# A change to a kernel

A Trainium2 kernel in Tile for eight cores. Each change is traced through the code before it is run; then its result is given, and at the end why.

## The inputs

From the reference program:

~~~python
kernel_name = 'mk_sandwich_d1_jaxref_r4_8b3aa0'
~~~

The reference program's inputs, by name, type and shape, before any split over the cores:

~~~text
L0_attn_x: bfloat16 [4, 1024, 256]
L0_attn_Wq: bfloat16 [256, 256]
L0_attn_bq: bfloat16 [256]
L0_attn_Wk: bfloat16 [256, 256]
L0_attn_bk: bfloat16 [256]
L0_attn_Wv: bfloat16 [256, 256]
L0_attn_bv: bfloat16 [256]
L0_attn_Wp: bfloat16 [256, 256]
L0_attn_bp: bfloat16 [256]
L0_ffn_w1_w: bfloat16 [1024, 256]
L0_ffn_w1_s: bfloat16 [1024]
L0_ffn_w2_w: bfloat16 [1024, 256]
L0_ffn_w2_s: bfloat16 [1024]
L0_ffn_h1_w: bfloat16 [1024, 1024]
L0_ffn_h1_s: bfloat16 [1024]
L0_ffn_h2_w: bfloat16 [1024, 1024]
L0_ffn_h2_s: bfloat16 [1024]
L0_ffn_w3_w: bfloat16 [256, 1024]
L0_ffn_w3_s: bfloat16 [256]
~~~

## The kernel

This version passes the check below.

~~~python
import ml_dtypes
import numpy as np
import concourse.bass as bass
from concourse import mybir
BF = mybir.dt.bfloat16
F32 = mybir.dt.float32
ACT = mybir.ActivationFunctionType
ALU = mybir.AluOpType
AX = mybir.AxisListType
ET = mybir.EngineType
EPS = 1e-5
CORES = [list(range(8))]
GRAN = (3, 2)
def input_shard_spec():
    return {"L0_attn_x": (("core_a", "core_b"), None, None)}
class Filler:
    def __init__(self):
        self.gens = []
        self.slot = 0
        self.credit = 0.0
        self.sticky = None
    def add(self, prio, gen, delay=0):
        self.gens.append([prio, gen, self.slot + delay])
        self.gens.sort(key=lambda g: g[0])
    def fill(self, budget):
        self.slot += 1
        self.credit = min(self.credit + budget, 2 * budget)
        while self.credit > 0:
            for g in list(self.gens):
                if g[2] > self.slot or (g[0] >= 5 and self.sticky not in (None, g)):
                    continue
                try:
                    kind, v = next(g[1])
                except StopIteration:
                    self.gens.remove(g)
                    self.sticky = None if self.sticky is g else self.sticky
                    break
                if g[0] >= 5:
                    self.sticky = g if kind == "hold" else None
                if kind != "slot":
                    self.credit -= v
                else:
                    g[2] = self.slot + v
                break
            else:
                return
    def drain(self, step=1100):
        while self.gens:
            self.fill(step)
def cols(n):
    return ("pe", n / 1.95)
def hold(n):
    return ("hold", n / 1.95)
def kernel(tc, ins, outs):
    nc = tc.nc
    out = outs[0]
    x_in = ins["L0_attn_x"]
    pe, dve, act, pool, sp = nc.tensor, nc.vector, nc.scalar, nc.gpsimd, nc.sync
    pid = sp.partition_id()
    half = pid % 2
    ident_c = nc.inline_tensor(np.eye(128).astype(ml_dtypes.bfloat16), name="ident_c")
    with (
        tc.tile_pool(name="const", bufs=1) as cp,
        tc.tile_pool(name="work", bufs=2) as wp,
        tc.tile_pool(name="ps", bufs=1, space=bass.MemoryType.PSUM) as pp,
        tc.manual_schedule(engines={ET.PE, ET.Activation, ET.DVE, ET.Pool, ET.SP}),
    ):
        xs = cp.tile([128, 8, 256], BF, name="xs")
        xr = x_in[0]
        wraw = {n: cp.tile([128, 2, 256], BF, name=f"w{n}raw") for n in "qkvp"}
        def wload(n, eng):
            eng.dma_start(out=wraw[n][:], in_=ins[f"L0_attn_W{n}"].rearrange("(c p) f -> p c f", p=128))
        wload("q", act)
        wload("k", act)
        ident = cp.tile([128, 128], BF, name="ident")
        pool.dma_start(out=ident[:], in_=ident_c[:, :])
        for hf in range(2):
            sp.dma_start(
                out=xs[:, hf * 4 : hf * 4 + 4, :],
                in_=xr[bass.ds((half if hf == 0 else 1 - half) * 512, 512), :].rearrange("(p j) f -> p j f", j=4),
            )
        warm = cp.tile([128, 512], BF, name="warm")
        dve.memset(warm[:], 0.0)
        brow = cp.tile([128, 128], BF, name="brow")
        dve.memset(brow[:], 0.0)
        dve.memset(brow[64:68, :], 1.0)
        bprow = cp.tile([128, 256], BF, name="bprow")
        dve.memset(bprow[:], 0.0)
        e0 = cp.tile([128, 128], BF, name="e0")
        dve.memset(e0[:], 0.0)
        dve.memset(e0[0:1, :], 1.0)
        wqT = cp.tile([128, 2, 512], BF, name="wqT")
        wkT = cp.tile([128, 2, 512], BF, name="wkT")
        wvT = cp.tile([128, 2, 256], BF, name="wvT")
        wpT = cp.tile([128, 2, 256], BF, name="wpT")
        for t in (wqT, wkT):
            dve.memset(t[:].rearrange("p k (h e) -> p (k h) e", e=32)[:, :, 16:32], 0.0)
        V = cp.tile([128, 8, 288], BF, name="V")
        Vh = V[:, :, 0:272].rearrange("p s (h e) -> p s h e", e=17)
        pool.dma_start(
            out=brow[32:36, :].rearrange("c (g e) -> c g e", e=32)[:, :, 0:16],
            in_=ins["L0_attn_bq"].rearrange("(c g d) -> c g d", g=4, d=16),
        )
        pool.dma_start(
            out=brow[64:68, :].rearrange("c (g e) -> c g e", e=32)[:, :, 0:16],
            in_=ins["L0_attn_bk"].rearrange("(c g d) -> c g d", g=4, d=16),
        )
        nhalf = cp.tile([128, 8], F32, name="nhalf")
        pool.memset(nhalf[:], -0.5)
        pool.memset(Vh[:, :, :, 16:17], 1.0)
        pool.memset(V[:, :, 272:288], 0.0)
        wload("v", pool)
        bv_bc = cp.tile([128, 256], BF, name="bv_bc")
        pool.dma_start(out=bv_bc[:], in_=ins["L0_attn_bv"].rearrange("(o f) -> o f", o=1).to_broadcast([128, 256]))
        sp.dma_start(out=bprow[0:1, :], in_=ins["L0_attn_bp"].rearrange("(o f) -> o f", o=1))
        wload("p", sp)
        NAMES = ("w1", "w2", "h1", "h2", "w3")
        fT = {
            "w1": cp.tile([128, 2, 1024], BF, name="w1T"),
            "w2": cp.tile([128, 2, 1024], BF, name="w2T"),
            "h1": cp.tile([128, 8, 1024], BF, name="h1T"),
            "h2": cp.tile([128, 8, 1024], BF, name="h2T"),
            "w3": cp.tile([128, 8, 256], BF, name="w3T"),
        }
        sbc = {}
        for n in NAMES:
            N = 256 if n == "w3" else 1024
            sbc[n] = cp.tile([128, N], BF, name=f"sbc{n}")
            sp.dma_start(out=sbc[n][:], in_=ins[f"L0_ffn_{n}_s"].rearrange("(o f) -> o f", o=1).to_broadcast([128, N]))
        for n in NAMES:
            sp.dma_start_transpose(out=fT[n][:], in_=ins[f"L0_ffn_{n}_w"][:, :])
        def scale_w(n, k, eng):
            eng.tensor_tensor(fT[n][:, k, :], fT[n][:, k, :], sbc[n][:], ALU.mult)
        def bank(tag, shape, dt=F32, name="ps"):
            if tag == "s0":
                t = pp.tile([128, 3, 512], F32, name=name, tag="s0", bufs=1)
            elif tag == "s1":
                t = pp.tile([128, 2, 512], F32, name=name, tag="s1", bufs=1)
            else:
                return pp.tile(shape, dt, name=name, tag=tag, bufs=1)
            return t
        def psA(shape, dt=F32, name="psA"):
            return bank("mA", shape, dt, name)
        def psB(shape, dt=F32, name="psB"):
            return bank("mB", shape, dt, name)
        wut = pp.tile([128, 512], F32, name="wu", tag="pv", bufs=1)
        def warmup(n):
            for _ in range(n):
                pe.matmul(wut[:], warm[:, 0:128], warm[:], start=True, stop=True)
        def rstd_of(mv, n, tag):
            ve = wp.tile([128, n], F32, name="ve", tag=f"ve{tag}")
            dve.tensor_scalar(ve[:], mv[:, :, 1], EPS, None, ALU.add)
            rs = wp.tile([128, n], F32, name="rs", tag=f"rs{tag}", bufs=4)
            pool.tensor_tensor(rs[:], ve[:], nhalf[:, 0:n], ALU.pow)
            return rs
        def w_alpha(n, eng=dve):
            al = wp.tile([128, 2], F32, name="al", tag="al", bufs=4)
            if eng is act:
                for c in range(2):
                    ab = wp.tile([128, 256], BF, name="ab", tag="ab_")
                    act.activation(ab[:], wraw[n][:, c, :], ACT.Abs, accum_out=al[:, c : c + 1])
                return al
            dve.tensor_reduce(al[:], wraw[n][:], AX.X, ALU.add, apply_absolute_value=True)
            return al
        def w_sign(n):
            sg = wp.tile([128, 2, 256], BF, name="sg", tag="sg", bufs=3)
            act.activation(sg[:], wraw[n][:], ACT.Sign)
            return sg
        def w_scale(n, sg, al):
            wb = wp.tile([128, 2, 256], BF, name="wb", tag="wb")
            sc = (0.25 if n == "q" else 1.0) / 256.0
            for c in range(2):
                dve.tensor_scalar(wb[:, c, :], sg[:, c, :], al[:, c : c + 1], sc, ALU.mult, ALU.mult)
            return wb
        def w_scale_pool(sg, al):
            a2 = wp.tile([128, 2, 1], F32, name="a2", tag="a2")
            pool.tensor_scalar(a2[:], al[:].rearrange("p (c o) -> p c o", o=1), 1.0 / 256.0, None, ALU.mult)
            wb = wp.tile([128, 2, 256], BF, name="wb", tag="wb")
            pool.tensor_tensor(wb[:], sg[:], a2[:].to_broadcast([128, 2, 256]), ALU.mult)
            return wb
        def w_trans_pe(wb, ps):
            for kc in range(2):
                for c in range(2):
                    pe.transpose(ps[:, kc, c * 128 : (c + 1) * 128], wb[:, c, kc * 128 : (kc + 1) * 128], ident[:])
        def w_trans_evac(n, dst, ps):
            if n in "qk":
                dve.tensor_copy(
                    dst[:].rearrange("p k (h e) -> p k h e", e=32)[:, :, :, 0:16],
                    ps.rearrange("p k (h d) -> p k h d", d=16),
                )
            else:
                dve.tensor_copy(dst[:], ps)
        def w_trans(n, wb, dst, ps):
            w_trans_pe(wb, ps)
            w_trans_evac(n, dst, ps)
        xn = cp.tile([128, 8, 256], BF, name="xn")
        xnT = cp.tile([128, 2, 1024], BF, name="xnT")
        def ln_stat(j0):
            st = wp.tile([128, 2, 6], F32, name="st", tag="st1")
            mv = wp.tile([128, 2, 2], F32, name="mv", tag="mv1", bufs=4)
            for j in range(2):
                dve.bn_stats(st[:, j, :], xs[:, j0 + j, :])
            for j in range(2):
                dve.bn_aggr(mv[:, j, :], st[:, j, :])
            return mv, rstd_of(mv, 2, "1")
        def ln_norm(j0, mv, rs, engs):
            if act in engs:
                nb = wp.tile([128, 2], F32, name="nb", tag="nb")
                dve.scalar_tensor_tensor(nb[:], mv[:, :, 0], -1.0, rs[:], ALU.mult, ALU.mult)
            for j, eng in enumerate(engs):
                if eng is act:
                    act.activation(
                        xn[:, j0 + j, :], xs[:, j0 + j, :], ACT.Identity, scale=rs[:, j : j + 1], bias=nb[:, j : j + 1]
                    )
                else:
                    dve.tensor_scalar(
                        xn[:, j0 + j, :], xs[:, j0 + j, :], mv[:, j, 0:1], rs[:, j : j + 1], ALU.subtract, ALU.mult
                    )
        def ln_trans(j0, ps):
            for j in range(2):
                for kc in range(2):
                    pe.transpose(
                        ps[:, kc, j * 128 : (j + 1) * 128], xn[:, j0 + j, kc * 128 : (kc + 1) * 128], ident[:]
                    )
            dve.tensor_copy(xnT[:, :, j0 * 128 : (j0 + 2) * 128], ps)
        QT = cp.tile([128, 4, 512], BF, name="QT")
        KT = cp.tile([128, 4, 1024], BF, name="KT")
        ready = set()
        def qproj(j, ps):
            ready.add(("Q", j))
            for c in range(4):
                for kc in range(2):
                    pe.matmul(
                        ps[:, c, :],
                        wqT[:, kc, c * 128 : (c + 1) * 128],
                        xnT[:, kc, j * 128 : (j + 1) * 128],
                        start=kc == 0,
                        stop=kc == 1,
                    )
            dve.tensor_tensor(
                QT[:, :, j * 128 : (j + 1) * 128],
                ps[:],
                bqc[:].rearrange("p (c o) -> p c o", o=1).to_broadcast([128, 4, 128]),
                ALU.add,
            )
        def kproj(c, hf, ps, eng=None):
            ready.add(("K", c, hf))
            for kc in range(2):
                pe.matmul(
                    ps[:],
                    wkT[:, kc, c * 128 : (c + 1) * 128],
                    xnT[:, kc, hf * 512 : (hf + 1) * 512],
                    start=kc == 0,
                    stop=kc == 1,
                )
            d = KT[:, c, hf * 512 : (hf + 1) * 512]
            if eng is act:
                act.activation(d, ps[:], ACT.Identity, bias=bkc[:, c : c + 1])
            else:
                dve.tensor_scalar(d, ps[:], bkc[:, c : c + 1], None, ALU.add)
        def vproj(s0, ps):
            ready.update((("V", s0), ("V", s0 + 1)))
            for i in range(2):
                s = s0 + i
                for kc in range(2):
                    pe.matmul(
                        ps[:, i, :], xnT[:, kc, s * 128 : (s + 1) * 128], wvT[:, kc, :], start=kc == 0, stop=kc == 1
                    )
            dve.tensor_tensor(
                Vh[:, s0 : s0 + 2, :, 0:16],
                ps[:].rearrange("p s (h d) -> p s h d", d=16),
                bv_bc[:].rearrange("p (o h d) -> p o h d", o=1, d=16).to_broadcast([128, 2, 16, 16]),
                ALU.add,
            )
        dummy = wp.tile([128, 1], F32, name="dummy", tag="dummy")
        act.activation(dummy[:], warm[:, 0:1], ACT.Exp)
        s0t, s1t = bank("s0", None), bank("s1", None)
        def bview(t, b):
            return t[:, b, 0:256].bitcast(BF).rearrange("p (a b) -> p a b", b=256)
        bps = s0t[:, 2, 0:64].bitcast(BF)
        bcol = cp.tile([128, 128], F32, name="bcol")
        bqc = cp.tile([128, 4], F32, name="bqc")
        bkc = bcol[:, 64:68]
        warmup(13)
        alq = w_alpha("q")
        sgq = w_sign("q")
        alk = w_alpha("k")
        sgk = w_sign("k")
        pe.transpose(bps, brow[:], ident[:])
        act.copy(bcol[:], bps)
        act.mul(bqc[:], bcol[:, 32:36], 0.25)
        warmup(3)
        mva, rsa = ln_stat(0)
        mvb, rsb = ln_stat(2)
        wbq = w_scale("q", sgq, alq)
        sgv = w_sign("v")
        ln_norm(0, mva, rsa, (act, dve))
        ln_norm(2, mvb, rsb, (act, dve))
        wbk = w_scale("k", sgk, alk)
        w_trans("q", wbq, wqT, bview(s0t, 0))
        alv = w_alpha("v", act)
        warmup(1)
        w_trans_pe(wbk, bview(s1t, 0))
        ln_trans(0, bview(s0t, 1))
        w_trans_evac("k", wkT, bview(s1t, 0))
        warmup(1)
        ln_trans(2, bview(s1t, 1))
        qproj(0, psA([128, 4, 128]))
        kproj(0, 0, psB([128, 512]), act)
        kproj(1, 0, pp.tile([128, 512], F32, name="k1", tag="pv", bufs=1))
        kproj(2, 0, psA([128, 512]))
        def a0_filler():
            t = [0]
            def ps(shape, dt=F32):
                t[0] ^= 1
                return psA(shape, dt) if t[0] else psB(shape, dt)
            mvc, rsc = ln_stat(4)
            t[0] = 1
            kproj(3, 0, ps([128, 512]))
            mvd, rsd = ln_stat(6)
            yield cols(1024)
            wbv = w_scale_pool(sgv, alv)
            ln_norm(4, mvc, rsc, (dve, dve))
            w_trans("v", wbv, wvT, ps([128, 2, 256], BF)[:])
            yield cols(512)
            ln_trans(4, ps([128, 2, 256], BF)[:])
            yield cols(512)
            ln_norm(6, mvd, rsd, (dve, dve))
            vproj(0, ps([128, 2, 256]))
            yield cols(1024)
            ln_trans(6, ps([128, 2, 256], BF)[:])
            yield cols(512)
            vproj(2, ps([128, 2, 256]))
            yield cols(1024)
            kproj(0, 1, ps([128, 512]), act)
            yield cols(1024)
            kproj(1, 1, ps([128, 512]), act)
            yield cols(1024)
            vproj(4, ps([128, 2, 256]))
            yield cols(1024)
            kproj(2, 1, ps([128, 512]))
            yield cols(1024)
            kproj(3, 1, ps([128, 512]))
            yield cols(1024)
            vproj(6, ps([128, 2, 256]))
            yield cols(1024)
            qproj(1, ps([128, 4, 128]))
            yield cols(1024)
            sgp = w_sign("p")
            alp = w_alpha("p", act)
            wbp = w_scale_pool(sgp, alp)
            qproj(2, ps([128, 4, 128]))
            yield cols(1024)
            yield ("slot", 1)
            w_trans("p", wbp, wpT, ps([128, 2, 256], BF)[:])
            ready.add("P")
            yield cols(512)
            qproj(3, ps([128, 4, 128]))
            yield cols(1024)
        fil = Filler()
        a0 = a0_filler()
        fil.add(0, a0)
        def need(*keys):
            while not ready.issuperset(keys):
                next(a0)
        pool_work = [("w1", 0), ("w1", 1), ("w2", 0), ("w2", 1)] + [("h1", k) for k in range(4)]
        dve_work = [("h1", k) for k in range(4, 8)] + [("h2", k) for k in range(8)] + [("w3", k) for k in range(8)]
        def scaled(n):
            for lst, eng in ((pool_work, pool), (dve_work, dve)):
                while any(w == n for w, _ in lst):
                    scale_w(*lst.pop(0), eng)
        x1 = cp.tile([128, 4, 256], F32, name="x1")
        nmr = cp.tile([128, 4], F32, name="nmr")
        xT = cp.tile([128, 4, 2, 128], BF, name="xT")
        state = {"tail": False, "rot": 0, "stage": 0}
        def ln_stats1(src, tag):
            st = wp.tile([128, 6], F32, name="st", tag=f"st{tag}")
            mv = wp.tile([128, 1, 2], F32, name="mv", tag=f"mv{tag}")
            dve.bn_stats(st[:], src)
            dve.bn_aggr(mv[:, 0, :], st[:])
            return mv, rstd_of(mv, 1, tag)
        def trans2(src, dst):
            ps = psB([128, 2, 128], BF, "tps")
            for kc in range(2):
                pe.transpose(ps[:, kc, :], src[:, kc * 128 : (kc + 1) * 128], ident[:])
            dve.tensor_copy(dst, ps[:])
        def chain(ch, y):
            yT = wp.tile([128, 2, 128], BF, name="yT", tag="yT")
            need("P")
            trans2(y, yT[:])
            yield cols(256)
            yield ("slot", 1)
            zp = psB([128, 256], F32, "zp")
            pe.matmul(zp[:], e0[:], bprow[:], start=True, stop=False)
            for kc in range(2):
                pe.matmul(zp[:], yT[:, kc, :], wpT[:, kc, :], start=False, stop=kc == 1)
            mv, rs = ln_stats1(zp[:], "z")
            yield cols(768)
            yield ("slot", 1)
            xc = x1[:, ch, :]
            dve.scalar_tensor_tensor(xc, zp[:], rs[:], xs[:, ch, :], ALU.mult, ALU.add)
            mv2, rs2 = ln_stats1(xc, "z2")
            dve.tensor_tensor(nmr[:, ch : ch + 1], mv[:, :, 0], rs[:], ALU.mult)
            yield ("slot", 2)
            xn2 = wp.tile([128, 256], BF, name="xn2", tag="xn2")
            dve.tensor_scalar(xn2[:], xc, mv2[:, 0, 0:1], rs2[:], ALU.subtract, ALU.mult)
            yield ("slot", 1)
            trans2(xn2, xT[:, ch, :, :])
            yield cols(256)
            fil.add(5 + ch, ffn(ch), 1)
        hT = [cp.tile([128, 8, 128], BF, name=f"hT{c}") for c in range(4)]
        g1 = [cp.tile([128, 8, 128], F32, name=f"g1_{c}") for c in range(3)]
        h2T = [cp.tile([128, 8, 128], BF, name=f"h2T{c}") for c in range(4)]
        h3T = [cp.tile([128, 8, 128], BF, name=f"h3T{c}") for c in range(4)]
        ob = cp.tile([128, 4, 256], BF, name="ob")
        def bulk_ps(shape, name):
            if not state["tail"]:
                return psA(shape, F32, name)
            state["rot"] = (state["rot"] + 1) % 3
            tag = ("mA", "s0", "s1")[state["rot"]]
            if tag == "mA":
                return psA(shape, F32, name)
            t = bank(tag, None)
            v = t[:, 0, :]
            return v.rearrange("p (a b) -> p a b", b=shape[-1]) if len(shape) == 3 else v[:, 0 : shape[-1]]
        def ff1_half(ch, j0, ab):
            scaled("w1")
            scaled("w2")
            ps = bulk_ps([128, 4, 128], "f1")
            for w, n in enumerate(("w1", "w2")):
                for i in range(2):
                    j = j0 + i
                    for kc in range(2):
                        pe.matmul(
                            ps[:, w * 2 + i, :],
                            fT[n][:, kc, j * 128 : (j + 1) * 128],
                            xT[:, ch, kc, :],
                            start=kc == 0,
                            stop=kc == 1,
                        )
            return ps
        def silu_mul(th, a, b, dst, n):
            u = wp.tile([128, n, 128], F32, name="u", tag=f"u{n}")
            dve.scalar_tensor_tensor(u[:], th, 1.0, a, ALU.add, ALU.mult)
            dve.scalar_tensor_tensor(dst, b, 0.5, u[:], ALU.mult, ALU.mult)
        def hid(n, src, j0, nj, name):
            scaled(n)
            ps = bulk_ps([128, 4, 128], name)
            for i in range(nj):
                j = j0 + i
                for k in range(8):
                    pe.matmul(
                        ps[:, i, :],
                        fT[n][:, k, j * 128 : (j + 1) * 128],
                        src[:, k, :],
                        start=k == 0,
                        stop=k == 7,
                    )
                yield hold(1024)
            state["ps"] = ps
        def ffn(ch):
            while state["stage"] < ch:
                yield ("slot", 1)
            if not state["tail"]:
                ab = wp.tile([128, 2, 8, 128], F32, name="ab", tag="ab", bufs=1)
                for j0 in range(0, 8, 2):
                    ps = ff1_half(ch, j0, ab)
                    dve.tensor_copy(
                        ab[:, :, j0 : j0 + 2, :], ps[:].rearrange("p (w i) t -> p w i t", w=2)
                    )
                    yield cols(1024)
                    yield ("slot", 1)
                th = wp.tile([128, 8, 128], F32, name="th", tag="th8", bufs=1)
                act.activation(th[:], ab[:, 0, :, :], ACT.Tanh, scale=0.5)
                yield ("slot", 1)
                for j0 in (0, 4):
                    silu_mul(
                        th[:, j0 : j0 + 4, :],
                        ab[:, 0, j0 : j0 + 4, :],
                        ab[:, 1, j0 : j0 + 4, :],
                        hT[ch][:, j0 : j0 + 4, :],
                        4,
                    )
                    yield ("slot", 1)
                yield ("slot", 1)
            else:
                for j0 in range(0, 8, 2):
                    ps = ff1_half(ch, j0, None)
                    yield hold(1024)
                    th = wp.tile([128, 2, 128], F32, name="th", tag="th2")
                    act.activation(th[:], ps[:, 0:2, :], ACT.Tanh, scale=0.5)
                    silu_mul(th[:], ps[:, 0:2, :], ps[:, 2:4, :], hT[ch][:, j0 : j0 + 2, :], 2)
                yield ("slot", 1)
            raw = []
            for j0 in (0, 4):
                yield from hid("h1", hT[ch], j0, 4, "f2")
                if state["tail"]:
                    act.activation(h2T[ch][:, j0 : j0 + 4, :], state["ps"][:], ACT.Gelu)
                else:
                    dve.tensor_copy(g1[ch][:, j0 : j0 + 4, :], state["ps"][:])
                    raw.append(j0)
                yield ("slot", 1)
            state["stage"] = ch + 1
            while not state["tail"]:
                yield ("slot", 1)
            for j0 in raw:
                act.activation(h2T[ch][:, j0 : j0 + 4, :], g1[ch][:, j0 : j0 + 4, :], ACT.Gelu)
            yield ("slot", 1)
            for j0 in (0, 4):
                yield from hid("h2", h2T[ch], j0, 4, "f3")
                act.activation(h3T[ch][:, j0 : j0 + 4, :], state["ps"][:], ACT.Gelu)
            yield ("slot", 2)
            scaled("w3")
            ps = bulk_ps([128, 256], "f4")
            for k in range(8):
                pe.matmul(ps[:], h3T[ch][:, k, :], fT["w3"][:, k, :], start=k == 0, stop=k == 7)
            mv, rs = ln_stats1(ps[:], "f")
            yield hold(2048)
            o = wp.tile([128, 256], F32, name="o", tag="o")
            cc = wp.tile([128, 1], F32, name="cc", tag="cc")
            dve.scalar_tensor_tensor(o[:], ps[:], rs[:], x1[:, ch, :], ALU.mult, ALU.add)
            dve.scalar_tensor_tensor(cc[:], mv[:, :, 0], rs[:], nmr[:, ch : ch + 1], ALU.mult, ALU.add)
            dve.tensor_scalar(ob[:, ch, :], o[:], cc[:], None, ALU.subtract)
            if ch == 2:
                gather(0, 3)
            elif ch == 3:
                gather(3, 4)
        gat = [cp.tile([128, 8, 768], BF, name="gat0"), cp.tile([128, 8, 256], BF, name="gat1")]
        def gather(a, b):
            g = gat[a // 3]
            with tc.collective(replica_groups=CORES, shared_outs=[g[:]], sems=1) as cc:
                (recv,) = cc.sems
                n = cc.remote_dma_broadcast_einops(
                    g[:], ob[:, a:b, :].rearrange("p t f -> p (t f)"), remote_sem=recv, repeat="R p f -> S p R f"
                )
                cc.wait_inc(recv, n, acquire=[g[:]])
            dst = out.rearrange("b (h p j) f -> p (b h) j f", h=2, p=128, j=4)
            for tt in range(b - a):
                sp.dma_start(out=dst[:, :, a + tt, :], in_=g[:].rearrange("p r (t f) -> p r t f", f=256)[:, :, tt, :])
        units = []
        for ch in range(4):
            if ch == 0:
                units += [(ch, c, g, sh) for sh in range(2) for c in range(4) for g in range(4)]
            else:
                units += [(ch, c, g, sh) for c in range(4) for sh in range(2) for g in range(4)]
        slots = []
        i = 0
        while i < len(units):
            n = min(GRAN[len(slots) % 2], len(units) - i)
            slots.append(units[i : i + n])
            i += n
        pvq = []
        pvt = [None]
        def do_pv(limit, force=False):
            while pvq and pvq[0][0] <= limit:
                sl, P, u, (ch, c, g, sh) = pvq.pop(0)
                idx = done[0] % 32
                if idx == 0:
                    pvt[0] = pp.tile([128, 512], F32, name="pv", tag="pv", bufs=1)
                pv = pvt[0][:].rearrange("p (h e) -> p h e", e=32)
                h = c * 4 + g
                need(*[("V", sh * 4 + si) for si in range(4)])
                for si in range(4):
                    s = sh * 4 + si
                    pe.matmul(
                        pv[:, h, :],
                        P[:, u, si * 128 : (si + 1) * 128],
                        V[:, s, h * 17 : h * 17 + 32],
                        start=(idx == 0 and si == 0),
                        stop=(sh == 1 and si == 3),
                        skip_group_check=True,
                    )
                done[0] += 1
                if idx == 31:
                    rc = wp.tile([128, 16, 1], F32, name="rc", tag="rc")
                    dve.reciprocal(rc[:], pv[:, :, 16:17])
                    y = wp.tile([128, 256], BF, name="y", tag="y")
                    dve.tensor_tensor(
                        y[:].rearrange("p (h d) -> p h d", d=16),
                        pv[:, :, 0:16],
                        rc[:].to_broadcast([128, 16, 16]),
                        ALU.mult,
                    )
                    fil.add(1, chain(ch, y), 2)
                    pvt[0] = None
                    if not force:
                        break
        done = [0]
        for i, grp in enumerate(slots):
            n = len(grp)
            need(*[k for ch, c, g, sh in grp for k in (("Q", ch), ("K", c, sh))])
            ps = bank(f"s{i % 2}", None, name="sc")
            for si in range(4):
                for u, (ch, c, g, sh) in enumerate(grp):
                    s = sh * 4 + si
                    pe.matmul(
                        ps[:, u, si * 128 : (si + 1) * 128],
                        KT[32 * g : 32 * g + 32, c, s * 128 : (s + 1) * 128],
                        QT[32 * g : 32 * g + 32, c, ch * 128 : (ch + 1) * 128],
                        start=True,
                        stop=True,
                    )
            P = wp.tile([128, GRAN[i % 2], 512], BF, name="P", tag=f"P{i % 2}", bufs=4)
            act.activation(P[:, 0:n, :], ps[:, 0:n, :], ACT.Exp)
            for u, un in enumerate(grp):
                pvq.append((i, P, u, un))
            lag = 6 if i < 10 else 2 if i >= 13 else 14 - i + 2
            do_pv(i - lag)
            fil.fill(900 if i < 12 else 500)
            if i >= 4 and i % 2 == 0 and pool_work:
                scale_w(*pool_work.pop(0), pool)
            if i >= 14 and dve_work:
                scale_w(*dve_work.pop(0), dve)
        do_pv(len(slots), force=True)
        state["tail"] = True
        fil.drain()
~~~

## The check

Each version is built for the chip and then run in the instruction-level simulator with its race detector on. The run must end, and the outputs must be finite and agree with the reference within bounds. A version can fail by a data race, a semaphore race, a deadlock, NaN or inf, wrong values, a read of memory that it has not written, or a refusal by the build. The simulator fills memory that was never written with NaN and refuses most reads of bytes that still belong to an earlier tile. Tile gives a tile its slot at its first write; tiles of one tag take their slots in the order in which the code first writes them, while other ready work may be reordered; a deadlock over slots is found when the kernel is built.

## Change 1, to the kernel above

~~~diff
--- before.py
+++ after.py
@@ -163,11 +163,11 @@
             dve.tensor_reduce(al[:], wraw[n][:], AX.X, ALU.add, apply_absolute_value=True)
             return al
         def w_sign(n):
-            sg = wp.tile([128, 2, 256], BF, name="sg", tag="sg", bufs=3)
+            sg = wp.tile([128, 2, 256], BF, name="sg", tag="sg", bufs=4)
             act.activation(sg[:], wraw[n][:], ACT.Sign)
             return sg
         def w_scale(n, sg, al):
-            wb = wp.tile([128, 2, 256], BF, name="wb", tag="wb")
+            wb = wp.tile([128, 2, 256], BF, name="wb", tag="wb", bufs=4)
             sc = (0.25 if n == "q" else 1.0) / 256.0
             for c in range(2):
                 dve.tensor_scalar(wb[:, c, :], sg[:, c, :], al[:, c : c + 1], sc, ALU.mult, ALU.mult)
@@ -175,24 +175,28 @@
         def w_scale_pool(sg, al):
             a2 = wp.tile([128, 2, 1], F32, name="a2", tag="a2")
             pool.tensor_scalar(a2[:], al[:].rearrange("p (c o) -> p c o", o=1), 1.0 / 256.0, None, ALU.mult)
-            wb = wp.tile([128, 2, 256], BF, name="wb", tag="wb")
+            wb = wp.tile([128, 2, 256], BF, name="wb", tag="wb", bufs=4)
             pool.tensor_tensor(wb[:], sg[:], a2[:].to_broadcast([128, 2, 256]), ALU.mult)
             return wb
         def w_trans_pe(wb, ps):
             for kc in range(2):
                 for c in range(2):
                     pe.transpose(ps[:, kc, c * 128 : (c + 1) * 128], wb[:, c, kc * 128 : (kc + 1) * 128], ident[:])
-        def w_trans_evac(n, dst, ps):
+        def copy(eng, dst, src):
+            if eng is act:
+                act.copy(dst, src)
+            else:
+                dve.tensor_copy(dst, src)
+        def w_trans(n, wb, dst, ps, eng=dve):
+            w_trans_pe(wb, ps)
             if n in "qk":
-                dve.tensor_copy(
+                copy(
+                    eng,
                     dst[:].rearrange("p k (h e) -> p k h e", e=32)[:, :, :, 0:16],
                     ps.rearrange("p k (h d) -> p k h d", d=16),
                 )
             else:
-                dve.tensor_copy(dst[:], ps)
-        def w_trans(n, wb, dst, ps):
-            w_trans_pe(wb, ps)
-            w_trans_evac(n, dst, ps)
+                copy(eng, dst[:], ps)
         xn = cp.tile([128, 8, 256], BF, name="xn")
         xnT = cp.tile([128, 2, 1024], BF, name="xnT")
         def ln_stat(j0):
@@ -216,13 +220,13 @@
                     dve.tensor_scalar(
                         xn[:, j0 + j, :], xs[:, j0 + j, :], mv[:, j, 0:1], rs[:, j : j + 1], ALU.subtract, ALU.mult
                     )
-        def ln_trans(j0, ps):
+        def ln_trans(j0, ps, eng=dve):
             for j in range(2):
                 for kc in range(2):
                     pe.transpose(
                         ps[:, kc, j * 128 : (j + 1) * 128], xn[:, j0 + j, kc * 128 : (kc + 1) * 128], ident[:]
                     )
-            dve.tensor_copy(xnT[:, :, j0 * 128 : (j0 + 2) * 128], ps)
+            copy(eng, xnT[:, :, j0 * 128 : (j0 + 2) * 128], ps)
         QT = cp.tile([128, 4, 512], BF, name="QT")
         KT = cp.tile([128, 4, 1024], BF, name="KT")
         ready = set()
@@ -274,10 +278,11 @@
             )
         dummy = wp.tile([128, 1], F32, name="dummy", tag="dummy")
         act.activation(dummy[:], warm[:, 0:1], ACT.Exp)
-        s0t, s1t = bank("s0", None), bank("s1", None)
+        s0t = pp.tile([128, 3, 1024], BF, name="s0t", tag="s0", bufs=1)
+        s1t = pp.tile([128, 2, 1024], BF, name="s1t", tag="s1", bufs=1)
         def bview(t, b):
-            return t[:, b, 0:256].bitcast(BF).rearrange("p (a b) -> p a b", b=256)
-        bps = s0t[:, 2, 0:64].bitcast(BF)
+            return t[:, b, 0:512].rearrange("p (a b) -> p a b", b=256)
+        bps = s0t[:, 2, 0:128]
         bcol = cp.tile([128, 128], F32, name="bcol")
         bqc = cp.tile([128, 4], F32, name="bqc")
         bkc = bcol[:, 64:68]
@@ -290,71 +295,67 @@
         act.copy(bcol[:], bps)
         act.mul(bqc[:], bcol[:, 32:36], 0.25)
         warmup(3)
+        sgv = w_sign("v")
+        alv = w_alpha("v", act)
+        wbv = w_scale_pool(sgv, alv)
         mva, rsa = ln_stat(0)
         mvb, rsb = ln_stat(2)
+        ln_norm(0, mva, rsa, (dve, dve))
         wbq = w_scale("q", sgq, alq)
-        sgv = w_sign("v")
-        ln_norm(0, mva, rsa, (act, dve))
-        ln_norm(2, mvb, rsb, (act, dve))
         wbk = w_scale("k", sgk, alk)
-        w_trans("q", wbq, wqT, bview(s0t, 0))
-        alv = w_alpha("v", act)
+        ln_trans(0, bview(s0t, 1), act)
+        w_trans("q", wbq, wqT, bview(s0t, 0), act)
+        ln_norm(2, mvb, rsb, (dve, dve))
         warmup(1)
-        w_trans_pe(wbk, bview(s1t, 0))
-        ln_trans(0, bview(s0t, 1))
-        w_trans_evac("k", wkT, bview(s1t, 0))
-        warmup(1)
+        w_trans("k", wbk, wkT, bview(s1t, 0))
         ln_trans(2, bview(s1t, 1))
         qproj(0, psA([128, 4, 128]))
+        sgp = w_sign("p")
+        alp = w_alpha("p", act)
+        wbp = w_scale_pool(sgp, alp)
         kproj(0, 0, psB([128, 512]), act)
         kproj(1, 0, pp.tile([128, 512], F32, name="k1", tag="pv", bufs=1))
+        mvc, rsc = ln_stat(4)
         kproj(2, 0, psA([128, 512]))
+        mvd, rsd = ln_stat(6)
         def a0_filler():
             t = [0]
             def ps(shape, dt=F32):
                 t[0] ^= 1
                 return psA(shape, dt) if t[0] else psB(shape, dt)
-            mvc, rsc = ln_stat(4)
+            nxt = ("slot", 1)
             t[0] = 1
             kproj(3, 0, ps([128, 512]))
-            mvd, rsd = ln_stat(6)
-            yield cols(1024)
-            wbv = w_scale_pool(sgv, alv)
+            yield nxt
+            w_trans("v", wbv, wvT, ps([128, 2, 256], BF)[:])
+            yield nxt
             ln_norm(4, mvc, rsc, (dve, dve))
-            w_trans("v", wbv, wvT, ps([128, 2, 256], BF)[:])
-            yield cols(512)
+            ln_norm(6, mvd, rsd, (dve, dve))
+            yield nxt
             ln_trans(4, ps([128, 2, 256], BF)[:])
-            yield cols(512)
-            ln_norm(6, mvd, rsd, (dve, dve))
+            yield nxt
             vproj(0, ps([128, 2, 256]))
-            yield cols(1024)
             ln_trans(6, ps([128, 2, 256], BF)[:])
-            yield cols(512)
+            yield nxt
+            kproj(0, 1, ps([128, 512]), act)
             vproj(2, ps([128, 2, 256]))
-            yield cols(1024)
-            kproj(0, 1, ps([128, 512]), act)
-            yield cols(1024)
+            yield nxt
             kproj(1, 1, ps([128, 512]), act)
-            yield cols(1024)
+            yield nxt
+            kproj(2, 1, ps([128, 512]))
             vproj(4, ps([128, 2, 256]))
-            yield cols(1024)
-            kproj(2, 1, ps([128, 512]))
-            yield cols(1024)
+            yield nxt
             kproj(3, 1, ps([128, 512]))
-            yield cols(1024)
+            yield nxt
             vproj(6, ps([128, 2, 256]))
-            yield cols(1024)
+            yield nxt
             qproj(1, ps([128, 4, 128]))
-            yield cols(1024)
-            sgp = w_sign("p")
-            alp = w_alpha("p", act)
-            wbp = w_scale_pool(sgp, alp)
+            yield nxt
+            w_trans("p", wbp, wpT, ps([128, 2, 256], BF)[:])
+            ready.add("P")
+            yield nxt
             qproj(2, ps([128, 4, 128]))
             yield cols(1024)
-            yield ("slot", 1)
-            w_trans("p", wbp, wpT, ps([128, 2, 256], BF)[:])
-            ready.add("P")
-            yield cols(512)
             qproj(3, ps([128, 4, 128]))
             yield cols(1024)
         fil = Filler()
@@ -363,8 +364,8 @@
         def need(*keys):
             while not ready.issuperset(keys):
                 next(a0)
-        pool_work = [("w1", 0), ("w1", 1), ("w2", 0), ("w2", 1)] + [("h1", k) for k in range(4)]
-        dve_work = [("h1", k) for k in range(4, 8)] + [("h2", k) for k in range(8)] + [("w3", k) for k in range(8)]
+        pool_work = [("w1", 0), ("w1", 1), ("w2", 0), ("w2", 1)] + [("h1", k) for k in range(7)]
+        dve_work = [("h1", 7)] + [("h2", k) for k in range(8)] + [("w3", k) for k in range(8)]
         def scaled(n):
             for lst, eng in ((pool_work, pool), (dve_work, dve)):
                 while any(w == n for w, _ in lst):
@@ -607,9 +608,9 @@
             lag = 6 if i < 10 else 2 if i >= 13 else 14 - i + 2
             do_pv(i - lag)
             fil.fill(900 if i < 12 else 500)
-            if i >= 4 and i % 2 == 0 and pool_work:
+            if i >= 2 and i % 2 == 0 and pool_work:
                 scale_w(*pool_work.pop(0), pool)
-            if i >= 14 and dve_work:
+            if i >= 14 and i % 2 == 0 and dve_work:
                 scale_w(*dve_work.pop(0), dve)
         do_pv(len(slots), force=True)
         state["tail"] = True
~~~

### Trace

1. The diff in order:
- `sg` goes to `bufs=4`, and `wb` to `bufs=4` at both sites (SBUF, pool `work`).
- `copy` is new. `w_trans_evac` is folded into `w_trans`, and `w_trans` and `ln_trans` gain `eng`.
- `s0t` and `s1t` become BF tiles `[128,3,1024]` and `[128,2,1024]` on tags `s0` and `s1`. `bview` and `bps` slice them directly.
- The prologue is reordered. `wbv`, `wbp` and stats 4 and 6 move out of the filler, and every `ln_norm` is on DVE.
- The filler yields `("slot", 1)`, and `qproj(2)` now follows `P`.
- Three more `h1` slices go to Pool. Pool scaling starts at i=2, and DVE scaling runs on even i.

2. PSUM shapes. `s0t` is 3 × 1024 × 2 = 6144 bytes, three banks, the same as `[128,3,512]` F32. `s1t` is two banks. With mA, mB and pv that makes eight. `bview` takes 512 BF = 1024 bytes at a bank start; `bps` takes 256 bytes of bank 2. The transposes have BF input and BF output, with even unit-step runs. The geometry is equal to the old bitcast.

3. Is `act.copy` from BF PSUM into the strided `wqT` legal? ScalarE reads PSUM at any dtype, and the write is to SBUF. The pattern is partition plus k, h, d, within four dimensions. The gaps at 16:32 still come from the DVE memset on `wqT`. `ln_trans(0, ..., act)` reads bank 1 of `s0t` while PE writes bank 0, so the two engines are in different banks.

4. Can the prologue order form a cycle?
- ACT: sign q, sign k, `bcol`, `bqc`, sign v, two Abs, copy to `xnT`, copy to `wqT`, sign p, two Abs, `kproj(0,0)` evacuation.
- Pool: scale v, pow a, pow b, scale p, pow c, pow d.
- PE: brow transpose, `ln_trans(0)`, q, k, `ln_trans(2)`, `qproj(0)`, the kprojs.
- DVE: `w_alpha` q and k, stats, norm 0, scale q and k, norm 2, k evacuation, xnT evacuation, `qproj` evacuation, `k1`, stats 4, kproj 2, stats 6.

Each wait points to something earlier in the text. `kproj(2,0)` needs mA, which the `qproj(0)` evacuation frees earlier on DVE. `k1` takes `pv` after the last `warmup(1)`. No cycle appears.

5. Pool tags. `sg` has 4 writers for 4 slots; `wb` is v, q, k, p in 4 slots; `al` is 4 in 4; `mv1` and `rs1` have 4 users and 4 slots; `a2` has two. `nb` is no longer allocated, because no list contains `act`. No slot wait arises among these.

6. Does the filler deliver before `need`? One slot-yield step runs per `fill`.
- Step 1 (i=0) gives K(3,0), needed at i=4 (units 10 to 12).
- Step 6 (i=5) gives K(0,1) and V2, V3. K(0,1) is needed at i=6, and V0 to V3 by `do_pv(0)` at i=6.
- Step 8 (i=7) gives K(2,1), needed at i=9. Step 9 (i=8) gives K(3,1), needed at i=11.
- Step 10 (i=9) gives V6, V7, needed at i=11, where the limit is 6. Step 11 (i=10) gives Q1, needed at i=12.
- Step 12 (i=11) gives P.

At i=12 credit is min(1800+500, 1000) = 1000. `qproj(2)` costs 525, leaving 475, so `qproj(3)` runs too.

7. `qproj(2)` now lands in mB, which `chain` shares while `zp` lives across yields. Could the two interleave and block PE against DVE? Unit 31 is in slot 12. `do_pv(i - lag)` reaches 12 at i=14, and `fil.add(1, chain(ch, y), 2)` delays it further. The filler's last tile was at i=12, so they never meet.

8. P buffers. The Exp of slot i needs slot i−8 released; before it, pv work has been emitted through i−7. Four per parity is enough.

9. Scaling. Pool has 11 items at i=2,4,…,22; DVE has 17 at i=14,…,46. `scaled(n)` pops what is left before any matmul that uses it, so each slice is scaled once before use.

10. The SBUF total must be formed, since the growth is one more `sg` and two more `wb`, 3 × 1024 = 3072 bytes per partition. Bytes in `const`:
- xs 4096, wraw 4096, ident 256, warm 1024, brow 256, bprow 512, e0 256: 10496.
- wqT and wkT 4096, wvT and wpT 2048, V 4608, nhalf 32, bv_bc 512: 21792.
- fT 45056, sbc 8704: 75552.
- xn, xnT, QT 12288, KT 8192, bcol 512, bqc 16: 96560.
- x1 4096, nmr 16, xT 2048, hT 8192, g1 12288: 123200.
- h2T and h3T 16384, ob 2048, gat 16384: 158016.

11. Bytes in `work`, large tags:
- sg 4096, wb 4096, ab_ 1024, P0 12288, P1 8192: 29696.
- ab 8192, th8 4096, u4 4096, u2 2048, th2 2048: 50176.
- yT, xn2, y 3072, o 2048: 55296.

The sum is 158016 + 55296 = 213312 before any small tag. With 32-byte padding the small tags (al, a2, st*, mv*, ve*, rs*, rc, cc, dummy) add about 1.9 KB, giving near 215200.

12. What is the limit? The Trainium skill's SBUF page gives 224 KiB active less 16 KiB of descriptor scratch, about 208 KiB = 212992 bytes. The kernel issues Pool DMAs, which use that scratch. Before the change the total was 213312 − 3072 = 210240, plus about 1.95 KB with `nb`, near 212200: it fit with under 1 KB spare. After the change the large tiles alone exceed 212992 by 320 bytes, and dropping `nb` returns only 64. Tags hold their own slots, and no printed line lets `sg` or `wb` share with later tags.

13. Ranking: ordering, PSUM and data flow close on the printed lines. The one fault is capacity: `bufs=4` on `sg` and `wb` takes the pools past about 208 KiB, which allocation would meet before anything runs. The doubt is that the limit is stated as approximate. The forecast is a refusal by the build for space.

Verdict before the run: the build refuses it (chance of passing: 33 in 100).

### Result

The version was refused by the build.

~~~text
ValueError: Not enough space for pool "work" with 55.8125 kb per partition, max_allocated=0 in MemoryType.SB. There was 53.5 kb per partition left
Pool allocated at kernel.py:86
~~~

## Trying a fix

Steps 10 to 13 found it. Pool "work" asks for 55.8125 KB against 53.5 left: 2368 bytes over, set off by the 3072 that `bufs=4` adds on `sg` and `wb`. The DVE-only scratch `u4` and `u2` holds 6144 bytes; one buffer each returns 3072.

~~~diff
--- before.py
+++ after.py
@@ -442,5 +442,5 @@
             return ps
         def silu_mul(th, a, b, dst, n):
-            u = wp.tile([128, n, 128], F32, name="u", tag=f"u{n}")
+            u = wp.tile([128, n, 128], F32, name="u", tag=f"u{n}", bufs=1)
             dve.scalar_tensor_tensor(u[:], th, 1.0, a, ALU.add, ALU.mult)
             dve.scalar_tensor_tensor(dst, b, 0.5, u[:], ALU.mult, ALU.mult)
~~~

The pool falls to 52.8125 KB, 0.6875 KB under the 53.5 left. Each `u` is written and read by two adjacent DVE instructions, so the next write waits only for an earlier instruction of the same queue and no slot cycle can form. All of the change stays, including the slots that `wbv` and `wbp` hold until the filler. The risk left is an ordering or value fault in the moved prologue that the refusal hid; steps 3 to 9 show none. Chance of passing: 88 in 100.

The patched version passed the check.

The run confirms that space was the one fault the check finds; the patched version was not run on a chip. The patch cures it and keeps every line of the change. It gives up the second buffer of `u4` and of `u2`, so a later `silu_mul` must wait for the earlier one's read, which precedes it on DVE anyway. `u4` and `ab_` at one buffer each would free 2560 bytes, also enough by count.

## Why change 1 failed

The deciding rule is the allocator's, as the message shows it: a pool reserves slots times padded size for every tag, and all of it must fit in what the earlier pool `const` leaves. Nothing lets `sg` or `wb` lend its slots to later tags. The passing kernel needed 54144 bytes (3072 fewer for `sg` and `wb`, 64 more for `nb`), and its margin of 640 bytes was its protection.

On a chip. The build refuses this version, so no program exists and nothing reaches a chip.

The trace in hindsight. The forecast was right, and its cause is the real one. Steps 10 to 12 decided it, with their sums of growth, `const` and the large `work` tags against a margin "under 1 KB".

The result settles the doubt about an approximate limit. `work` got 54784 bytes, where 212992 − 158016 gives 54976. Padding `bqc` and `nmr` explains 32 of the 192 bytes between; the other 160 are not explained by the printed lines. The limit in step 12 rested on the Trainium skill's "about 208 KiB", and the gap did not alter the verdict.

The refusal left steps 2 to 9, on PSUM, order and filler timing, without a run. The patched version leaves the lines they treat as they were and passed, so the check found no second fault there.

To carry over. When a change raises `bufs` on SBUF tags in a kernel that already fills nearly all of the partition, add up every pool in bytes, slots times padded size, before weighing any question of order. Here 3072 added bytes met a margin of 640.
